# A change to a kernel

A Trainium2 kernel in raw Bass. Each change is traced through the code before it is run; then its result is given, and at the end why.

## The inputs

From the reference program:

~~~python
kernel_name = 'mk_conv_preact_d2_conv_nchw16_35c695'
~~~

The reference program's inputs, by name, type and shape:

~~~text
x: float32 [8, 16, 512, 512]
L0_conv_w_fft_real: float32 [16, 16, 3, 3, 3]
L0_conv_w_fft_imag: float32 [16, 16, 3, 3, 3]
L0_conv_rot_w: float32 [3, 16]
L0_conv_rot_b: float32 [3]
L0_conv_bn_gamma: float32 [3]
L0_conv_bn_beta: float32 [3]
L1_conv_weight: float32 [16, 16, 3, 3]
~~~

## The kernel

This version passes the check below. Parts that the changes do not touch are left out, as marked.

~~~python
from contextlib import ExitStack
import concourse.bass as bass
from concourse import mybir
F32 = mybir.dt.float32
F16 = mybir.dt.float16
ALU = mybir.AluOpType
ACT = mybir.ActivationFunctionType
AX = mybir.AxisListType
B, C, H, W = 8, 16, 512, 512
P = 128
NPIX = H * W
GROUP = 2
K3 = 27
PITCH = W // 2 + 1
TROWS = H // 4 + 1
FOUT = TROWS * PITCH
FIN = (TROWS + 1) * PITCH + 1
BANK = 512
CB = 3
CH = CB * BANK
NFULL = FOUT // CH
NCH = NFULL + 1
TAIL = FOUT - NFULL * CH
TWIN = FIN - NFULL * CH
ROWS_CH = 6
NS = 4
RING = NS * CH
STEPS = 2 * NCH
LAG = 3
BNLAG = 4
LEAD = 8
GN_EPS, BN_EPS = 1e-5, 1e-5
YS = 16.0
WS = 64.0
PXP = NPIX // P
ACHUNK = 4096
NACH = PXP * C // ACHUNK
ASLOTS = 4
_COLS = [("mask_g", 128), ("fold", 16), ("gm", 128), ("rep", 128), ("pair", 16), ("id16", 16),
         ("ones", 128), ("id0", 256), ("id1", 256), ("pmask", 2), ("row0", 1), ("rown", 1),
         ("u", 9), ("v", 9), ("cm", 4), ("sm", 3)]
COL = {}
# ... lines 43 to 46 left out
NCONST = _at
def conv_program(nc, x_pix, x_tiles, wf, rotw, small, w1band, consts, out):
    ctx = ExitStack()
    with ctx:
        def sb(name, shape, dt=F32):
            return ctx.enter_context(nc.sbuf_tensor(name, shape, dt))
        def sem(name):
            return ctx.enter_context(nc.semaphore(name))
        img = sb("img", [P, LEAD + FIN + 1])
        xy = sb("xy", [P, NS, CH])
        nat = sb("nat", [P, 2, RING + 2], F16)
        shf = sb("shf", [P, 2, 2, CH + 2], F16)
        wc = sb("wc", [P, 2, 2, 2, 2, 64], F16)
        cst = sb("cst", [P, NCONST])
        w32 = sb("w32", [P, 256])
        w132 = sb("w132", [P, 256])
        wtmp = sb("wtmp", [P, 256])
        stats = sb("stats", [P, (CB * NFULL + 2) * 6])
        gnp = sb("gnp", [P, 3, B])
        cur = sb("cur", [P, 2, 3])
# ... lines 67 to 73 left out
        zerof = sb("zerof", [P, PITCH])
        ps = ctx.enter_context(nc.psum_tensor("ps", [P, 8, 512], F32))
        taps = nc.dram_tensor("taps_scratch", [B, C, 5, 5, C], F32).ap()
        bands = nc.dram_tensor("bands_scratch", [B, P, 256], F32).ap()
        apix = img[:, 0:ASLOTS * ACHUNK].rearrange("p (s n) -> p s n", s=ASLOTS)
        o = ASLOTS * ACHUNK
# ... lines 80 to 92 left out
        def c(name, parts=P):
            a, z = COL[name]
            return cst[0:parts, a:z]
# ... lines 96 to 106 left out
        dve_step = sem("dve_step")
        x_in = [sem(f"x_in{s}") for s in range(NS)]
        w_in = sem("w_in")
        y_ready = sem("y_ready")
        hi_ready = sem("hi_ready")
        lo_ready = sem("lo_ready")
        shf_in = [sem(f"shf_in{s}") for s in range(2)]
        w_ready = sem("w_ready")
        pe_done = sem("pe_done")
        evac_done = sem("evac_done")
# ... lines 117 to 120 left out
        out_done = [sem(f"out_done{s}") for s in range(2)]
        y_raw = sem("y_raw")
        lo_part = sem("lo_part")
        row_done = sem("row_done")
        col_done = sem("col_done")
        passed = sem("passed")
        def hold(eng, signal, value):
            eng.wait_ge(signal, value)
            eng.sem_inc(passed, 1)
        block = ctx.enter_context(nc.Block())
        def step(b, layer, n):
            return b * STEPS + layer * NCH + n
        def ring(layer, r):
            return (layer * NCH + r) % NS
        def shf_count(b, layer, i, r):
            s = ring(layer, r)
            rounds = b * (STEPS // NS) + (layer * NCH) // NS + i + ((layer * NCH) % NS + r) // NS
            return rounds * (64 if s % 2 == 0 else 80) + (32, 32, 64, 80)[s]
        HALF = NCH // 2
        @block.sync
        def _(sp):
            for dst, src in ((cst[:, :], consts), (rw[:, :], rotw), (smallp[:, :], small),
                             (wfs[:, :], wf), (w132[:, :], w1band)):
                sp.dma_start(dst, src).then_inc(const_in, 16)
            with sp.Fori(0, B) as b:
                with sp.Fori(0, NACH // ASLOTS) as jj:
# ... lines 147 to 152 left out
            hold(sp, zve, Z_ZPAD)
# ... lines 154 to 161 left out
            for half in range(2):
                for r in range(2):
                    for ci in range(2):
                        g = ((half * 2 + r) * 2 + ci) * C
                        for kind in range(2):
                            row = 2 * (half if kind == 0 else 1 - half) + r
                            for dj in range(2):
                                cc = 2 * dj + ci
                                for a in range(2):
                                    m = ((kind * 2 + dj) * 2 + a) * 32
                                    src = taps[:, :, row + a, cc:cc + 2, :].rearrange("b c q o -> c b (q o)")
                                    sp.dma_start(band0[g:g + C, :, m:m + 32], src).then_inc(zdma, 16)
                                    n += 1
            hold(sp, zdma, 16 * n)
            sp.dma_start(bands.rearrange("b p m -> p b m"), band0).then_inc(zdma, 16)
            hold(sp, zdma, 16 * (n + 1))
            def load_x(b, i, r, width=CH):
                n = i * NS + r
                hold(sp, lo_ready, step(b, 0, n) + 1)
                sp.dma_start(xy[:, r, 0:width], x_tiles[b, :, bass.ds(n * CH, width)]).then_inc(x_in[r], 16)
            def make_shifted(t, layer, r, last=False):
                hold(sp, lo_ready, t + (5 if last else 6))
                hold(sp, pe_done, t + 3)
                s = ring(layer, r)
                q, base, width = s % 2, s * CH, (TAIL if last else CH) + 1
                sp.dma_start(shf[64:128, q, :, 0:width], nat[64:128, :, base:base + width]).then_inc(shf_in[q], 16)
                cuts = [0, width] if s < NS - 1 else [0, min(CH - PITCH, width // 2 if last else CH), width]
                for a, z in zip(cuts[:-1], cuts[1:]):
                    src = (base + PITCH + a) % RING
                    sp.dma_start(shf[0:64, q, :, a:z], nat[0:64, :, src:src + z - a]).then_inc(shf_in[q], 16)
            def store(b, i, r, width=CH):
                n = i * 2 + r
                hold(sp, evac_done, step(b, 1, n) + 9)
                hold(sp, out_done[r], 16 * (b * HALF + i + HALF))
                sp.dma_start(out[b, :, bass.ds(n * CH, width)], img[:, bass.ds(LEAD + n * CH, width)]
                             ).then_inc(out_done[r], 16)
            def store_late(b, k):
                n = NCH - 4 + k
                store(b, n // 2, n % 2, TAIL if n == NFULL else CH)
            with sp.Fori(0, B) as b:
                t0 = step(b, 0, 0)
                for n in range(NS):
                    load_x(b, 0, n)
                hold(sp, w_ready, 2 * b + 1)
                sp.dma_start(w32[:, :], bands[b]).then_inc(w_in, 16)
                for n in range(NS):
                    load_x(b, 1, n)
                    with sp.If(b > 0):
                        store_late(nc.s_assert_within(b - 1, 0, B - 1, skip_runtime_bounds_check_because="b > 0 here"), n)
                    make_shifted(t0 + n, 0, n)
                with sp.Fori(1, 4) as i:
                    for r in range(NS):
                        load_x(b, i + 1, r)
                        make_shifted(t0 + i * NS + r, 0, r)
                load_x(b, 5, 0)
                make_shifted(t0 + 16, 0, 0)
                load_x(b, 5, 1, TWIN)
                for n in range(17, NCH):
                    make_shifted(t0 + n, 0, n % NS, last=(n == NFULL))
                t1 = step(b, 1, 0)
                for n in range(NS):
                    make_shifted(t1 + n, 1, n)
                with sp.Fori(1, 5) as i:
                    for r in range(NS):
                        make_shifted(t1 + i * NS + r, 1, r)
                        store(b, i * 2 + r // 2 - 2, r % 2)
                make_shifted(t1 + 20, 1, 0)
                store(b, 8, 0)
                make_shifted(t1 + 21, 1, 1, last=True)
                store(b, 8, 1)
            for k in range(4):
                store_late(B - 1, k)
            for r in range(2):
                sp.wait_ge(out_done[r], 16 * (B + 1) * HALF)
        @block.tensor
        def _(pe):
            pe.sem_inc(a_gram, ASLOTS)
            pe.sem_inc(pe_done, 4)
            pe.wait_ge(a_zero, 1)
            with pe.Fori(0, B // 2) as bb:
                for h in range(2):
                    b = bb * 2 + h
                    acc = ps[:, h, 0:P]
                    pe.wait_ge(a_mask, b + 1)
                    nc.tensor.matmul(acc, zerof[:, 0:P], zerof[:, 0:P], start=True, stop=False)
                    with pe.Fori(0, NACH // ASLOTS) as jj:
                        for s in range(ASLOTS):
                            pe.wait_ge(a_in[s], 16 * (b * (NACH // ASLOTS) + jj + 1))
                            for q in range(ACHUNK // P):
                                blk = apix[:, s, q * P:(q + 1) * P]
                                mm = nc.tensor.matmul(acc, blk, blk, start=False, stop=False)
                            mm.then_inc(a_gram, 1)
                    nc.tensor.matmul(acc, zerof[:, 0:P], zerof[:, 0:P], start=False, stop=True).then_inc(zpe, 1)
            done = B
            def mm(out_, lhs, rhs, last=True):
                m = nc.tensor.matmul(out_, lhs, rhs, start=True, stop=True)
                if last:
                    m.then_inc(zpe, 1)
            pe.wait_ge(const_in, 16 * 5)
            pe.wait_ge(zve, Z_SUMS)
            for h in range(2):
                mm(ps[0:C, 2 + h, 0:512], c("fold"), gmask[:, 4 * h:4 * h + 4, :].rearrange("p b q -> p (b q)"), False)
            for b in range(B):
                mm(ps[0:C, 4, b:b + 1], sumc[:, b, :], c("ones")[:, 0:1], b == B - 1)
            pe.wait_ge(zve, Z_MOM)
            mm(ps[0:C, 4, 16:32], c("pair", C), zc[0:C, 0:16])
            pe.wait_ge(zve, Z_WA)
            for b in range(B):
                mm(ps[0:C, 4, 64 + 3 * b:67 + 3 * b], gram[:, b, :], zc[0:C, 72 + 3 * b:75 + 3 * b], b == B - 1)
            pe.wait_ge(zve, Z_FORMS)
            mm(ps[:, 5, 0:72], c("ones", C), zc[0:C, 96:168], False)
            mm(ps[:, 5, 128:152], c("rep", C), zc[0:C, 40:64])
            pe.wait_ge(zve, Z_T)
            mm(ps[0:9 * B, 6, 0:256], zt[:, :], wfs[:, :])
            def chunk(b, layer, i, r, width=CH, last=False):
                n = i * NS + r
                t = step(b, layer, n)
                s = ring(layer, r)
                pe.wait_ge(lo_ready, t + (5 if last else 6))
                pe.wait_ge(evac_done, t + 7)
                pe.wait_ge(shf_in[s % 2], shf_count(b, layer, i, r))
                for q in range((width + BANK - 1) // BANK):
                    w = min(BANK, width - q * BANK)
                    k = 0
                    for whl, xhl in ((0, 0), (1, 0), (0, 1)):
                        for dj in range(2):
                            for kind in range(2):
                                at_ = q * BANK + dj
                                tiles = shf[:, s % 2, xhl, at_:at_ + w] if kind else \
                                    nat[:, xhl, s * CH + at_:s * CH + at_ + w]
                                done = nc.tensor.matmul(
                                    ps[64 * kind:64 * kind + 64, CB * (s % 2) + q, 0:w],
                                    wc[:, layer, whl, kind, dj, :], tiles, start=(k == 0), stop=(k == 5))
                            k += 1
                done.then_inc(pe_done, 1)
            with pe.Fori(0, B) as b:
                for layer in range(2):
                    if layer == 1:
                        pe.wait_ge(st_in, b + 1)
                        nc.tensor.matmul(ps[:, 6, 0:2], c("gm"), sm[:, 2:4], start=True, stop=True).then_inc(st_pe, 1)
                    hold(pe, w_ready, 2 * b + layer + 2)
                    with pe.Fori(0, 5) as i:
                        for r in range(NS):
                            chunk(b, layer, i, r)
                    chunk(b, layer, 5, 0)
                    chunk(b, layer, 5, 1, TAIL, last=True)
        @block.scalar
        def _(act):
            act.sem_inc(evac_done, 8)
            act.wait_ge(zve, Z_VAR)
            nc.scalar.activation(zc[0:C, 64:72], zc[0:C, 32:40], ACT.Sqrt).then_inc(zac, 1)
            act.wait_ge(zve, Z_BNVAR)
            nc.scalar.activation(zc[:, 176:179], zc[:, 172:175], ACT.Sqrt).then_inc(zac, 1)
            act.wait_ge(zve, Z_ANGLE)
            nc.scalar.activation(zc[:, 232:240], zc[:, 224:232], ACT.Tanh).then_inc(zac, 1)
            act.wait_ge(zve, Z_COSARG)
            nc.scalar.activation(zc[:, 248:256], zc[:, 240:248], ACT.Sin).then_inc(zac, 1)
            act.wait_ge(zve, Z_PHASE)
            nc.scalar.activation(zc[:, 272:288], zc[:, 256:272], ACT.Sin).then_inc(zac, 1)
            def round_hi(b, layer, i, r, width=CH):
                t = step(b, layer, i * NS + r)
                s = ring(layer, r)
                act.wait_ge(y_ready, t + 1)
                act.wait_ge(pe_done, t + 1)
                nc.scalar.activation(nat[:, 0, s * CH:s * CH + width], xy[:, s, 0:width], ACT.Identity
                                     ).then_inc(hi_ready, 1)
            def evacuate(b, layer, i, r, width=CH):
                n = i * 2 + r
                t = step(b, layer, n)
                if layer == 0:
                    act.wait_ge(out_done[r], 16 * (b * HALF + i + 1))
                act.wait_ge(pe_done, t + 5)
                banks = ps[:, CB * r:CB * r + CB, :].rearrange("p a b -> p (a b)")
                nc.scalar.activation(img[:, bass.ds(LEAD + n * CH, width)], banks[:, 0:width], ACT.Identity,
                                     bias=cur[:, layer, 0:1], scale=1.0 / (YS * WS)).then_inc(evac_done, 1)
            def evacuate_n(b, layer, n):
                evacuate(b, layer, n // 2, n % 2, TAIL if n == NFULL else CH)
            with act.Fori(0, B) as b:
                for layer in range(2):
                    for n in range(NS):
                        round_hi(b, layer, 0, n)
                        if n >= LAG:
                            evacuate_n(b, layer, n - LAG)
                        elif layer == 0:
                            with act.If(b > 0):
                                evacuate_n(nc.s_assert_within(b - 1, 0, B - 1, skip_runtime_bounds_check_because="b > 0 here"),
                                           1, NCH - LAG + n)
                    with act.Fori(1, 5) as i:
                        for r in range(NS):
                            round_hi(b, layer, i, r)
                            evacuate(b, layer, i * 2 + (r + 1) // 2 - 2, (r + 1) % 2)
                    for n in (20, 21):
                        round_hi(b, layer, 5, n % NS, TWIN if n == NFULL else CH)
                        evacuate_n(b, layer, n - LAG)
                    if layer == 0:
                        for n in range(NCH - LAG, NCH):
                            evacuate_n(b, 0, n)
                        act.wait_ge(st_var, b + 1)
                        nc.scalar.activation(sm[:, 8:9], sm[:, 7:8], ACT.Sqrt).then_inc(st_std, 1)
            for n in range(NCH - LAG, NCH):
                evacuate_n(B - 1, 1, n)
        @block.vector
        def _(ve):
            V = nc.vector
            ve.sem_inc(a_sum, ASLOTS)
            ve.sem_inc(a_mask, 2)
            ve.sem_inc(lo_ready, 4)
            ve.sem_inc(w_ready, 1)
            ve.sem_inc(out_done[0], 16 * HALF)
            ve.sem_inc(out_done[1], 16 * HALF)
            V.memset(zero[:, :], 0.0)
            V.memset(zerof[:, :], 0.0).then_inc(a_zero, 1)
            V.memset(img[:, LEAD + FOUT:], 0.0).then_inc(dve_step, 1)
            ve.wait_ge(const_in, 16 * 5)
            with ve.Fori(0, B // 2) as bb:
                for h in range(2):
                    b = bb * 2 + h
                    with ve.Fori(0, NACH // ASLOTS) as jj:
                        for s in range(ASLOTS):
                            ve.wait_ge(a_in[s], 16 * (b * (NACH // ASLOTS) + jj + 1))
                            V.tensor_reduce(psums[:, b, bass.ds(jj * ASLOTS + s, 1), :].rearrange("p j c -> p (j c)"),
                                            apix[:, s, :].rearrange("p (k c) -> p c k", c=C),
# ... lines 384 to 387 left out
            count = [0]
            def link(ins):
                count[0] += 1
                ins.then_inc(zve, 1)
                ve.wait_ge(zve, count[0])
                return count[0]
            pe_steps = [B]
            act_steps = [0]
            def after_pe():
                pe_steps[0] += 1
                ve.wait_ge(zpe, pe_steps[0])
            def after_act():
                act_steps[0] += 1
                ve.wait_ge(zac, act_steps[0])
            def at(k, n):
                assert k == n, (k, n)
# ... lines 404 to 425 left out
            def newton(inv, std, var, tmp):
                link(V.reciprocal(inv, std))
                link(V.tensor_tensor(tmp, inv, inv, ALU.mult))
                link(V.tensor_tensor(tmp, tmp, var, ALU.mult))
                link(V.tensor_scalar(tmp, tmp, -0.5, 1.5, ALU.mult, ALU.add))
                link(V.tensor_tensor(inv, inv, tmp, ALU.mult))
# ... lines 432 to 452 left out
            def bo(a):
                return a.rearrange("p (b o) -> p b o", o=3)
            def ob(a):
                return a.rearrange("p (b o) -> p o b", o=3)
# ... lines 457 to 513 left out
            at(link(V.tensor_copy(tapsb, ps[0:9 * B, 6, 0:256])), Z_TAPS)
            V.tensor_scalar(w132[:, :], w132[:, :], WS, None, ALU.mult).then_inc(dve_step, 1)
            ve.wait_ge(dve_step, 2)
            PER_IMAGE = 1 + 2 + 2 + 4 + 2 + 7 + 2
            mark = [0]
            def chain(ins, b):
                mark[0] += 1
                ins.then_inc(dve_step, 1)
                ve.wait_ge(dve_step, b * PER_IMAGE + mark[0] + 2)
            def weights(b, layer, w):
                chain(V.scalar_tensor_tensor(wtmp[:, :], c("id0" if layer == 0 else "id1"), cur[:, layer, 2:3], w,
                                             ALU.mult, ALU.add), b)
                hi = wc[:, layer, 0].rearrange("p a b m -> p (a b m)")
                lo = wc[:, layer, 1].rearrange("p a b m -> p (a b m)")
                chain(V.tensor_copy(hi, wtmp[:, :]), b)
                V.tensor_tensor(lo, wtmp[:, :], hi, ALU.subtract).then_inc(w_ready, 1)
            def normalize(dst, src, layer):
                return V.tensor_scalar(dst, src, cur[:, layer, 0:1], cur[:, layer, 1:2], ALU.subtract, ALU.mult)
            def split_lo(b, layer, i, r, width=CH):
                t = step(b, layer, i * NS + r)
                s = ring(layer, r)
                ve.wait_ge(hi_ready, t + 1)
                lo = V.tensor_tensor(nat[:, 1, s * CH:s * CH + width], xy[:, s, 0:width],
                                     nat[:, 0, s * CH:s * CH + width], ALU.subtract)
                if s == 0:
                    lo.then_inc(lo_part, 1)
                    ve.wait_ge(lo_part, b * 11 + layer * 6 + i + 1)
                    V.tensor_copy(nat[:, :, RING:RING + 1], nat[:, :, 0:1]).then_inc(lo_ready, 1)
                else:
                    lo.then_inc(lo_ready, 1)
            def y0(b, i, r, first=False, last=False):
                n = i * NS + r
                width, rows = (TWIN, 5) if last else (CH, ROWS_CH)
                ve.wait_ge(x_in[r], 16 * (b * (6 if r < 2 else 5) + i + 1))
                normalize(xy[:, r, 0:width], xy[:, r, 0:width], 0).then_inc(y_raw, 1)
                ve.wait_ge(y_raw, b * NCH + n + 1)
                if first:
                    V.tensor_copy(xy[:, r, 1:PITCH], zerof[:, 1:PITCH])
                if last:
                    V.tensor_copy(xy[:, r, TAIL + 1:TAIL + PITCH], zerof[:, 1:PITCH])
                edge = xy[:, r, bass.ds(n * (ROWS_CH * PITCH - CH), (rows - 1) * PITCH + 1)]
                V.tensor_copy(edge[:, 0:(rows - 1) * PITCH + 1:PITCH], zero[:, 0:rows]).then_inc(y_ready, 1)
            def mask_row(b, first):
                at_ = LEAD + (0 if first else FOUT - PITCH)
                V.tensor_scalar(img[:, at_:at_ + PITCH], img[:, at_:at_ + PITCH],
                                c("row0" if first else "rown"), None, ALU.mult).then_inc(row_done, 1)
                hold(ve, row_done, 2 * b + (1 if first else 2))
            def sum_x1(b, n, last=False):
                width, rows = (TAIL, 4) if last else (CH, ROWS_CH)
                ve.wait_ge(evac_done, step(b, 0, n) + 9)
                if last:
                    mask_row(b, False)
                pairs = img[:, bass.ds(LEAD - 1 + n * (ROWS_CH * PITCH), rows * PITCH)].rearrange(
                    "p (k s) -> p k s", s=PITCH)[:, :, 0:2]
                V.tensor_tensor(pairs, pairs, c("pmask").unsqueeze(1).to_broadcast([P, rows, 2]),
                                ALU.mult).then_inc(col_done, 1)
                ve.wait_ge(col_done, b * NCH + n + 1)
                for k in range((width + BANK - 1) // BANK):
                    w = min(BANK, width - BANK * k)
                    ins = V.bn_stats(stats[:, bass.ds((n * CB + k) * 6, 6)],
                                     img[:, bass.ds(LEAD + n * CH + BANK * k, w)])
                return ins
            def y1(b, i, r, width=CH):
                n = i * NS + r
                s = ring(1, r)
                ve.wait_ge(lo_ready, step(b, 1, n) + 1)
                normalize(xy[:, s, 0:width], img[:, bass.ds(LEAD + n * CH, width)], 1).then_inc(y_ready, 1)
            with ve.Fori(0, B) as b:
                mark[0] = 0
                chain(V.tensor_copy(cur[:, 0, :], gnp[:, :, bass.ds(b, 1)].rearrange("p f b -> p (f b)")), b)
                y0(b, 0, 0, first=True)
                y0(b, 0, 1)
                split_lo(b, 0, 0, 0)
                ve.wait_ge(w_in, 16 * (b + 1))
                weights(b, 0, w32[:, :])
                split_lo(b, 0, 0, 1)
                for n in (2, 3):
                    y0(b, 0, n)
                    split_lo(b, 0, 0, n)
                ve.wait_ge(evac_done, step(b, 0, 0) + 9)
                mask_row(b, True)
                with ve.Fori(1, 5) as i:
                    for r in range(NS):
                        y0(b, i, r)
                        sum_x1(b, (i - 1) * NS + r)
                        split_lo(b, 0, i, r)
                y0(b, 5, 0)
                sum_x1(b, 16)
                split_lo(b, 0, 5, 0)
                y0(b, 5, 1, last=True)
                sum_x1(b, 17)
                split_lo(b, 0, 5, 1, TWIN)
                for n in range(18, NFULL):
                    sum_x1(b, n)
                mark[0] += 1
                sum_x1(b, NFULL, last=True).then_inc(dve_step, 1)
# ... lines 610 to 635 left out
                weights(b, 1, w132[:, :])
                per_image = mark[0]
                for n in range(1, 3):
                    y1(b, 0, n + 1)
                    split_lo(b, 1, 0, n)
                y1(b, 1, 0)
                split_lo(b, 1, 0, 3)
                with ve.Fori(1, 5) as i:
                    for r in range(NS):
                        y1(b, i + (r + 1) // NS, (r + 1) % NS)
                        split_lo(b, 1, i, r)
                y1(b, 5, 1, TWIN)
                split_lo(b, 1, 5, 0)
                split_lo(b, 1, 5, 1, TWIN)
            assert per_image == PER_IMAGE, (per_image, PER_IMAGE)
Z_ZPAD = 1
Z_SUMS = 2
Z_MOM = Z_SUMS + 4 + 16
Z_VAR = Z_MOM + 4
Z_WA = Z_VAR + 5 + 3 + 3
Z_FORMS = Z_WA + 1 + 6 + 1
Z_BNVAR = Z_FORMS + 2 + 2 + 3 + 2 + 3 + 2 + 2
Z_ANGLE = Z_BNVAR + 5 + 1 + 3 + 1
Z_COSARG = Z_ANGLE + 1
Z_PHASE = Z_COSARG + 2
Z_T = Z_PHASE + 10 + 6 + 18
Z_TAPS = Z_T + 1
def constants():
    import numpy as np
    k = np.zeros((P, NCONST), np.float32)
    def put(name, a):
        lo, hi = COL[name]
        a = np.asarray(a, np.float32)
        k[0:a.shape[0], lo:hi] = a.reshape(a.shape[0], hi - lo)
# ... lines 670 to 681 left out
    for kind in range(2):
# ... lines 683 to 702 left out
    put("cm", np.tile(np.abs(fs)[:, None] == np.arange(4), (2, 1)))
    put("sm", np.tile((np.abs(fs)[:, None] == np.arange(1, 4)) * np.sign(fs)[:, None], (2, 1)))
# ... lines 705 to 710 left out
    rows = np.zeros((B, 4, 2, C, TROWS + 1, PITCH), np.float32)
# ... lines 712 to 732 left out
def kernel(x, L0_conv_w_fft_real, L0_conv_w_fft_imag, L0_conv_rot_w, L0_conv_rot_b, L0_conv_bn_gamma,
# ... lines 734 to 740 left out
    args = [nc.dram_tensor(name, a.shape, F32, kind="ExternalInput").ap() for name, a in arrays.items()]
    out = nc.dram_tensor("out", (B, P, FOUT), F32, kind="ExternalOutput").ap()
# ... lines 743 to 747 left out
~~~

## The check

Each version is built for the chip and then run in the instruction-level simulator with its race detector on. The run must end, and the outputs must be finite and agree with the reference within bounds. A version can fail by a data race, a semaphore race, a deadlock, NaN or inf, wrong values, a read of memory that it has not written, or a refusal by the build. The simulator fills memory that was never written with NaN and refuses most reads of bytes that still belong to an earlier tile.

## Change 1, to the kernel above

~~~diff
--- before.py
+++ after.py
@@ -16,18 +16,22 @@
 FOUT = TROWS * PITCH
 FIN = (TROWS + 1) * PITCH + 1
 BANK = 512
-CB = 3
+CB = 2
 CH = CB * BANK
 NFULL = FOUT // CH
 NCH = NFULL + 1
 TAIL = FOUT - NFULL * CH
 TWIN = FIN - NFULL * CH
-ROWS_CH = 6
-NS = 4
+ROWS_CH = 4
+NS = 6
 RING = NS * CH
+NP = 3
 STEPS = 2 * NCH
-LAG = 3
-BNLAG = 4
+THIRD = NCH // NP
+AHEAD = 5
+LAG = 5
+SUM_LAG = 7
+PRIMED = 8
 LEAD = 8
 GN_EPS, BN_EPS = 1e-5, 1e-5
 YS = 16.0
@@ -53,15 +57,14 @@
         def sem(name):
             return ctx.enter_context(nc.semaphore(name))
         img = sb("img", [P, LEAD + FIN + 1])
-        xy = sb("xy", [P, NS, CH])
         nat = sb("nat", [P, 2, RING + 2], F16)
-        shf = sb("shf", [P, 2, 2, CH + 2], F16)
+        shf = sb("shf", [P, NS, 2, CH + 2], F16)
         wc = sb("wc", [P, 2, 2, 2, 2, 64], F16)
         cst = sb("cst", [P, NCONST])
         w32 = sb("w32", [P, 256])
         w132 = sb("w132", [P, 256])
         wtmp = sb("wtmp", [P, 256])
-        stats = sb("stats", [P, (CB * NFULL + 2) * 6])
+        stats = sb("stats", [P, (CB * NFULL + 1) * 6])
         gnp = sb("gnp", [P, 3, B])
         cur = sb("cur", [P, 2, 3])
         sm = sb("sm", [P, 32])
@@ -75,8 +78,9 @@
         ps = ctx.enter_context(nc.psum_tensor("ps", [P, 8, 512], F32))
         taps = nc.dram_tensor("taps_scratch", [B, C, 5, 5, C], F32).ap()
         bands = nc.dram_tensor("bands_scratch", [B, P, 256], F32).ap()
-        apix = img[:, 0:ASLOTS * ACHUNK].rearrange("p (s n) -> p s n", s=ASLOTS)
-        o = ASLOTS * ACHUNK
+        o = LEAD + AHEAD * CH
+        apix = img[:, o:o + ASLOTS * ACHUNK].rearrange("p (s n) -> p s n", s=ASLOTS)
+        o += ASLOTS * ACHUNK
         psums = img[:, o:o + B * NACH * C].rearrange("p (b j c) -> p b j c", b=B, j=NACH)
         o += B * NACH * C
         gmask = img[:, o:o + B * P].rearrange("p (b q) -> p b q", b=B)
@@ -110,7 +114,7 @@
         y_ready = sem("y_ready")
         hi_ready = sem("hi_ready")
         lo_ready = sem("lo_ready")
-        shf_in = [sem(f"shf_in{s}") for s in range(2)]
+        shf_in = [sem(f"shf_in{s}") for s in range(NS)]
         w_ready = sem("w_ready")
         pe_done = sem("pe_done")
         evac_done = sem("evac_done")
@@ -118,7 +122,7 @@
         st_pe = sem("st_pe")
         st_var = sem("st_var")
         st_std = sem("st_std")
-        out_done = [sem(f"out_done{s}") for s in range(2)]
+        out_done = [sem(f"out_done{s}") for s in range(NP)]
         y_raw = sem("y_raw")
         lo_part = sem("lo_part")
         row_done = sem("row_done")
@@ -128,15 +132,16 @@
             eng.wait_ge(signal, value)
             eng.sem_inc(passed, 1)
         block = ctx.enter_context(nc.Block())
-        def step(b, layer, n):
-            return b * STEPS + layer * NCH + n
+        def step(b, layer, i, r):
+            return b * STEPS + layer * NCH + i * NS + r
         def ring(layer, r):
             return (layer * NCH + r) % NS
-        def shf_count(b, layer, i, r):
-            s = ring(layer, r)
-            rounds = b * (STEPS // NS) + (layer * NCH) // NS + i + ((layer * NCH) % NS + r) // NS
-            return rounds * (64 if s % 2 == 0 else 80) + (32, 32, 64, 80)[s]
-        HALF = NCH // 2
+        def rounds(b, layer, i, r):
+            return b * (STEPS // NS) + i + (layer * NCH + r) // NS
+        def width_of(n):
+            return TAIL if n == NFULL else CH
+        def first_of(b):
+            return nc.s_assert_within(b - 1, 0, B - 1, skip_runtime_bounds_check_because="b > 0 here")
         @block.sync
         def _(sp):
             for dst, src in ((cst[:, :], consts), (rw[:, :], rotw), (smallp[:, :], small),
@@ -150,6 +155,9 @@
                         hold(sp, a_sum, k + 1)
                         sp.dma_start(apix[:, s, :], x_pix[b, :, bass.ds((jj * ASLOTS + s) * ACHUNK, ACHUNK)]
                                      ).then_inc(a_in[s], 16)
+            for n in range(AHEAD):
+                sp.dma_start(img[:, LEAD + n * CH:LEAD + (n + 1) * CH], x_tiles[0, :, n * CH:(n + 1) * CH]
+                             ).then_inc(x_in[n], 16)
             hold(sp, zve, Z_ZPAD)
             sp.dma_start(taps.rearrange("b c p q o -> (b c) (p q o)"), zpad).then_inc(zdma, 16)
             hold(sp, zdma, 16)
@@ -176,67 +184,70 @@
             sp.dma_start(bands.rearrange("b p m -> p b m"), band0).then_inc(zdma, 16)
             hold(sp, zdma, 16 * (n + 1))
             def load_x(b, i, r, width=CH):
+                hold(sp, out_done[r % NP], 16 * (b * THIRD + i * 2 + r // NP + 1))
                 n = i * NS + r
-                hold(sp, lo_ready, step(b, 0, n) + 1)
-                sp.dma_start(xy[:, r, 0:width], x_tiles[b, :, bass.ds(n * CH, width)]).then_inc(x_in[r], 16)
-            def make_shifted(t, layer, r, last=False):
-                hold(sp, lo_ready, t + (5 if last else 6))
-                hold(sp, pe_done, t + 3)
+                sp.dma_start(img[:, bass.ds(LEAD + n * CH, width)], x_tiles[b, :, bass.ds(n * CH, width)]
+                             ).then_inc(x_in[r % NS], 16)
+            def make_shifted(b, layer, i, r, last=False):
+                hold(sp, lo_ready, step(b, layer, i, r) + (1 if last else 2))
                 s = ring(layer, r)
-                q, base, width = s % 2, s * CH, (TAIL if last else CH) + 1
-                sp.dma_start(shf[64:128, q, :, 0:width], nat[64:128, :, base:base + width]).then_inc(shf_in[q], 16)
+                base, width = s * CH, (TAIL if last else CH) + 1
+                sp.dma_start(shf[64:128, s, :, 0:width], nat[64:128, :, base:base + width]).then_inc(shf_in[s], 16)
                 cuts = [0, width] if s < NS - 1 else [0, min(CH - PITCH, width // 2 if last else CH), width]
                 for a, z in zip(cuts[:-1], cuts[1:]):
                     src = (base + PITCH + a) % RING
-                    sp.dma_start(shf[0:64, q, :, a:z], nat[0:64, :, src:src + z - a]).then_inc(shf_in[q], 16)
+                    sp.dma_start(shf[0:64, s, :, a:z], nat[0:64, :, src:src + z - a]).then_inc(shf_in[s], 16)
             def store(b, i, r, width=CH):
-                n = i * 2 + r
-                hold(sp, evac_done, step(b, 1, n) + 9)
-                hold(sp, out_done[r], 16 * (b * HALF + i + HALF))
+                hold(sp, evac_done, step(b, 1, i, r) + 1 + PRIMED)
+                hold(sp, out_done[r % NP], 16 * (b * THIRD + i * 2 + r // NP + THIRD))
+                n = i * NS + r
                 sp.dma_start(out[b, :, bass.ds(n * CH, width)], img[:, bass.ds(LEAD + n * CH, width)]
-                             ).then_inc(out_done[r], 16)
+                             ).then_inc(out_done[r % NP], 16)
             def store_late(b, k):
-                n = NCH - 4 + k
-                store(b, n // 2, n % 2, TAIL if n == NFULL else CH)
+                n = NCH - LAG + k
+                store(b, 0, n, width_of(n))
             with sp.Fori(0, B) as b:
-                t0 = step(b, 0, 0)
-                for n in range(NS):
-                    load_x(b, 0, n)
                 hold(sp, w_ready, 2 * b + 1)
                 sp.dma_start(w32[:, :], bands[b]).then_inc(w_in, 16)
+                with sp.If(b > 0):
+                    for n in range(AHEAD):
+                        load_x(first_of(b) + 1, 0, n)
                 for n in range(NS):
-                    load_x(b, 1, n)
                     with sp.If(b > 0):
-                        store_late(nc.s_assert_within(b - 1, 0, B - 1, skip_runtime_bounds_check_because="b > 0 here"), n)
-                    make_shifted(t0 + n, 0, n)
+                        if n < LAG:
+                            store_late(first_of(b), n)
+                    load_x(b, 0, n + AHEAD)
+                    make_shifted(b, 0, 0, n)
                 with sp.Fori(1, 4) as i:
                     for r in range(NS):
-                        load_x(b, i + 1, r)
-                        make_shifted(t0 + i * NS + r, 0, r)
-                load_x(b, 5, 0)
-                make_shifted(t0 + 16, 0, 0)
-                load_x(b, 5, 1, TWIN)
-                for n in range(17, NCH):
-                    make_shifted(t0 + n, 0, n % NS, last=(n == NFULL))
-                t1 = step(b, 1, 0)
+                        load_x(b, i, r + AHEAD)
+                        make_shifted(b, 0, i, r)
+                for n in range(24, NCH):
+                    if n + AHEAD < NCH:
+                        load_x(b, 0, n + AHEAD, CH if n + AHEAD < NFULL else TWIN)
+                    make_shifted(b, 0, 0, n, last=(n == NFULL))
                 for n in range(NS):
-                    make_shifted(t1 + n, 1, n)
+                    make_shifted(b, 1, 0, n)
+                    if n >= LAG:
+                        store(b, 0, n - LAG)
                 with sp.Fori(1, 5) as i:
                     for r in range(NS):
-                        make_shifted(t1 + i * NS + r, 1, r)
-                        store(b, i * 2 + r // 2 - 2, r % 2)
-                make_shifted(t1 + 20, 1, 0)
-                store(b, 8, 0)
-                make_shifted(t1 + 21, 1, 1, last=True)
-                store(b, 8, 1)
-            for k in range(4):
+                        make_shifted(b, 1, i, r)
+                        if r >= LAG:
+                            store(b, i, r - LAG)
+                        else:
+                            store(b, i - 1, r + NS - LAG)
+                for n in range(30, NCH):
+                    make_shifted(b, 1, 0, n, last=(n == NFULL))
+                    store(b, 0, n - LAG)
+            for k in range(LAG):
                 store_late(B - 1, k)
-            for r in range(2):
-                sp.wait_ge(out_done[r], 16 * (B + 1) * HALF)
+            for r in range(NP):
+                sp.wait_ge(out_done[r], 16 * (B + 1) * THIRD)
         @block.tensor
         def _(pe):
             pe.sem_inc(a_gram, ASLOTS)
-            pe.sem_inc(pe_done, 4)
+            pe.sem_inc(pe_done, NS)
             pe.wait_ge(a_zero, 1)
             with pe.Fori(0, B // 2) as bb:
                 for h in range(2):
@@ -274,12 +285,11 @@
             pe.wait_ge(zve, Z_T)
             mm(ps[0:9 * B, 6, 0:256], zt[:, :], wfs[:, :])
             def chunk(b, layer, i, r, width=CH, last=False):
-                n = i * NS + r
-                t = step(b, layer, n)
+                t = step(b, layer, i, r)
                 s = ring(layer, r)
-                pe.wait_ge(lo_ready, t + (5 if last else 6))
-                pe.wait_ge(evac_done, t + 7)
-                pe.wait_ge(shf_in[s % 2], shf_count(b, layer, i, r))
+                pe.wait_ge(lo_ready, t + (1 if last else 2))
+                pe.wait_ge(evac_done, t + 1 - NP + PRIMED)
+                pe.wait_ge(shf_in[s], (48 if s == NS - 1 else 32) * (rounds(b, layer, i, r) + 1))
                 for q in range((width + BANK - 1) // BANK):
                     w = min(BANK, width - q * BANK)
                     k = 0
@@ -287,10 +297,10 @@
                         for dj in range(2):
                             for kind in range(2):
                                 at_ = q * BANK + dj
-                                tiles = shf[:, s % 2, xhl, at_:at_ + w] if kind else \
+                                tiles = shf[:, s, xhl, at_:at_ + w] if kind else \
                                     nat[:, xhl, s * CH + at_:s * CH + at_ + w]
                                 done = nc.tensor.matmul(
-                                    ps[64 * kind:64 * kind + 64, CB * (s % 2) + q, 0:w],
+                                    ps[64 * kind:64 * kind + 64, CB * (s % NP) + q, 0:w],
                                     wc[:, layer, whl, kind, dj, :], tiles, start=(k == 0), stop=(k == 5))
                             k += 1
                 done.then_inc(pe_done, 1)
@@ -303,11 +313,11 @@
                     with pe.Fori(0, 5) as i:
                         for r in range(NS):
                             chunk(b, layer, i, r)
-                    chunk(b, layer, 5, 0)
-                    chunk(b, layer, 5, 1, TAIL, last=True)
+                    for n in range(30, NCH):
+                        chunk(b, layer, 0, n, width_of(n), last=(n == NFULL))
         @block.scalar
         def _(act):
-            act.sem_inc(evac_done, 8)
+            act.sem_inc(evac_done, PRIMED)
             act.wait_ge(zve, Z_VAR)
             nc.scalar.activation(zc[0:C, 64:72], zc[0:C, 32:40], ACT.Sqrt).then_inc(zac, 1)
             act.wait_ge(zve, Z_BNVAR)
@@ -319,59 +329,57 @@
             act.wait_ge(zve, Z_PHASE)
             nc.scalar.activation(zc[:, 272:288], zc[:, 256:272], ACT.Sin).then_inc(zac, 1)
             def round_hi(b, layer, i, r, width=CH):
-                t = step(b, layer, i * NS + r)
+                t = step(b, layer, i, r)
                 s = ring(layer, r)
                 act.wait_ge(y_ready, t + 1)
-                act.wait_ge(pe_done, t + 1)
-                nc.scalar.activation(nat[:, 0, s * CH:s * CH + width], xy[:, s, 0:width], ACT.Identity
+                hold(act, pe_done, t + 1)
+                nc.scalar.activation(nat[:, 0, s * CH:s * CH + width],
+                                     img[:, bass.ds(LEAD + (i * NS + r) * CH, width)], ACT.Identity
                                      ).then_inc(hi_ready, 1)
             def evacuate(b, layer, i, r, width=CH):
-                n = i * 2 + r
-                t = step(b, layer, n)
-                if layer == 0:
-                    act.wait_ge(out_done[r], 16 * (b * HALF + i + 1))
-                act.wait_ge(pe_done, t + 5)
-                banks = ps[:, CB * r:CB * r + CB, :].rearrange("p a b -> p (a b)")
-                nc.scalar.activation(img[:, bass.ds(LEAD + n * CH, width)], banks[:, 0:width], ACT.Identity,
-                                     bias=cur[:, layer, 0:1], scale=1.0 / (YS * WS)).then_inc(evac_done, 1)
-            def evacuate_n(b, layer, n):
-                evacuate(b, layer, n // 2, n % 2, TAIL if n == NFULL else CH)
+                hold(act, pe_done, step(b, layer, i, r) + 1 + NS)
+                at_ = CB * (ring(layer, r) % NP)
+                banks = ps[:, at_:at_ + CB, :].rearrange("p a b -> p (a b)")
+                nc.scalar.activation(img[:, bass.ds(LEAD + (i * NS + r) * CH, width)], banks[:, 0:width],
+                                     ACT.Identity, bias=cur[:, layer, 0:1], scale=1.0 / (YS * WS)
+                                     ).then_inc(evac_done, 1)
             with act.Fori(0, B) as b:
                 for layer in range(2):
                     for n in range(NS):
                         round_hi(b, layer, 0, n)
                         if n >= LAG:
-                            evacuate_n(b, layer, n - LAG)
+                            evacuate(b, layer, 0, n - LAG)
                         elif layer == 0:
                             with act.If(b > 0):
-                                evacuate_n(nc.s_assert_within(b - 1, 0, B - 1, skip_runtime_bounds_check_because="b > 0 here"),
-                                           1, NCH - LAG + n)
+                                evacuate(first_of(b), 1, 0, NCH - LAG + n, width_of(NCH - LAG + n))
                     with act.Fori(1, 5) as i:
                         for r in range(NS):
                             round_hi(b, layer, i, r)
-                            evacuate(b, layer, i * 2 + (r + 1) // 2 - 2, (r + 1) % 2)
-                    for n in (20, 21):
-                        round_hi(b, layer, 5, n % NS, TWIN if n == NFULL else CH)
-                        evacuate_n(b, layer, n - LAG)
+                            if r >= LAG:
+                                evacuate(b, layer, i, r - LAG)
+                            else:
+                                evacuate(b, layer, i - 1, r + NS - LAG)
+                    for n in range(30, NCH):
+                        round_hi(b, layer, 0, n, TWIN if n == NFULL else CH)
+                        evacuate(b, layer, 0, n - LAG)
                     if layer == 0:
                         for n in range(NCH - LAG, NCH):
-                            evacuate_n(b, 0, n)
+                            evacuate(b, 0, 0, n, width_of(n))
                         act.wait_ge(st_var, b + 1)
                         nc.scalar.activation(sm[:, 8:9], sm[:, 7:8], ACT.Sqrt).then_inc(st_std, 1)
             for n in range(NCH - LAG, NCH):
-                evacuate_n(B - 1, 1, n)
+                evacuate(B - 1, 1, 0, n, width_of(n))
         @block.vector
         def _(ve):
             V = nc.vector
             ve.sem_inc(a_sum, ASLOTS)
             ve.sem_inc(a_mask, 2)
-            ve.sem_inc(lo_ready, 4)
             ve.sem_inc(w_ready, 1)
-            ve.sem_inc(out_done[0], 16 * HALF)
-            ve.sem_inc(out_done[1], 16 * HALF)
+            for r in range(NP):
+                ve.sem_inc(out_done[r], 16 * THIRD)
             V.memset(zero[:, :], 0.0)
             V.memset(zerof[:, :], 0.0).then_inc(a_zero, 1)
-            V.memset(img[:, LEAD + FOUT:], 0.0).then_inc(dve_step, 1)
+            V.memset(img[:, 0:LEAD], 0.0).then_inc(dve_step, 1)
             ve.wait_ge(const_in, 16 * 5)
             with ve.Fori(0, B // 2) as bb:
                 for h in range(2):
@@ -513,7 +521,6 @@
             after_pe()
             at(link(V.tensor_copy(tapsb, ps[0:9 * B, 6, 0:256])), Z_TAPS)
             V.tensor_scalar(w132[:, :], w132[:, :], WS, None, ALU.mult).then_inc(dve_step, 1)
-            ve.wait_ge(dve_step, 2)
             PER_IMAGE = 1 + 2 + 2 + 4 + 2 + 7 + 2
             mark = [0]
             def chain(ins, b):
@@ -530,43 +537,47 @@
             def normalize(dst, src, layer):
                 return V.tensor_scalar(dst, src, cur[:, layer, 0:1], cur[:, layer, 1:2], ALU.subtract, ALU.mult)
             def split_lo(b, layer, i, r, width=CH):
-                t = step(b, layer, i * NS + r)
                 s = ring(layer, r)
-                ve.wait_ge(hi_ready, t + 1)
-                lo = V.tensor_tensor(nat[:, 1, s * CH:s * CH + width], xy[:, s, 0:width],
+                ve.wait_ge(hi_ready, step(b, layer, i, r) + 1)
+                lo = V.tensor_tensor(nat[:, 1, s * CH:s * CH + width],
+                                     img[:, bass.ds(LEAD + (i * NS + r) * CH, width)],
                                      nat[:, 0, s * CH:s * CH + width], ALU.subtract)
                 if s == 0:
                     lo.then_inc(lo_part, 1)
-                    ve.wait_ge(lo_part, b * 11 + layer * 6 + i + 1)
+                    ve.wait_ge(lo_part, rounds(b, layer, i, r) + 1)
                     V.tensor_copy(nat[:, :, RING:RING + 1], nat[:, :, 0:1]).then_inc(lo_ready, 1)
                 else:
                     lo.then_inc(lo_ready, 1)
-            def y0(b, i, r, first=False, last=False):
+            def y0(b, i, r, width=CH):
+                ve.wait_ge(x_in[r % NS], 16 * (b * (6 if r % NS < 3 else 5) + i + r // NS + 1))
+                chunk = img[:, bass.ds(LEAD + (i * NS + r) * CH, width)]
+                normalize(chunk, chunk, 0).then_inc(y_raw, 1)
+            def zero_edge(b, i, r, last=False):
                 n = i * NS + r
-                width, rows = (TWIN, 5) if last else (CH, ROWS_CH)
-                ve.wait_ge(x_in[r], 16 * (b * (6 if r < 2 else 5) + i + 1))
-                normalize(xy[:, r, 0:width], xy[:, r, 0:width], 0).then_inc(y_raw, 1)
+                rows = 3 if last else ROWS_CH
                 ve.wait_ge(y_raw, b * NCH + n + 1)
-                if first:
-                    V.tensor_copy(xy[:, r, 1:PITCH], zerof[:, 1:PITCH])
+                if type(n) is int and n == 0:
+                    V.tensor_copy(img[:, LEAD + 1:LEAD + PITCH], zerof[:, 1:PITCH])
                 if last:
-                    V.tensor_copy(xy[:, r, TAIL + 1:TAIL + PITCH], zerof[:, 1:PITCH])
-                edge = xy[:, r, bass.ds(n * (ROWS_CH * PITCH - CH), (rows - 1) * PITCH + 1)]
+                    V.tensor_copy(img[:, LEAD + FOUT + 1:LEAD + FOUT + PITCH], zerof[:, 1:PITCH])
+                edge = img[:, bass.ds(LEAD + n * (ROWS_CH * PITCH), (rows - 1) * PITCH + 1)]
                 V.tensor_copy(edge[:, 0:(rows - 1) * PITCH + 1:PITCH], zero[:, 0:rows]).then_inc(y_ready, 1)
             def mask_row(b, first):
                 at_ = LEAD + (0 if first else FOUT - PITCH)
                 V.tensor_scalar(img[:, at_:at_ + PITCH], img[:, at_:at_ + PITCH],
                                 c("row0" if first else "rown"), None, ALU.mult).then_inc(row_done, 1)
                 hold(ve, row_done, 2 * b + (1 if first else 2))
-            def sum_x1(b, n, last=False):
-                width, rows = (TAIL, 4) if last else (CH, ROWS_CH)
-                ve.wait_ge(evac_done, step(b, 0, n) + 9)
+            def mask_columns(b, i, r, last=False):
+                ve.wait_ge(evac_done, step(b, 0, i, r) + 1 + PRIMED)
                 if last:
                     mask_row(b, False)
-                pairs = img[:, bass.ds(LEAD - 1 + n * (ROWS_CH * PITCH), rows * PITCH)].rearrange(
+                rows = 2 if last else ROWS_CH
+                pairs = img[:, bass.ds(LEAD - 1 + (i * NS + r) * (ROWS_CH * PITCH), rows * PITCH)].rearrange(
                     "p (k s) -> p k s", s=PITCH)[:, :, 0:2]
                 V.tensor_tensor(pairs, pairs, c("pmask").unsqueeze(1).to_broadcast([P, rows, 2]),
                                 ALU.mult).then_inc(col_done, 1)
+            def sum_x1(b, i, r, width=CH):
+                n = i * NS + r
                 ve.wait_ge(col_done, b * NCH + n + 1)
                 for k in range((width + BANK - 1) // BANK):
                     w = min(BANK, width - BANK * k)
@@ -574,39 +585,38 @@
                                      img[:, bass.ds(LEAD + n * CH + BANK * k, w)])
                 return ins
             def y1(b, i, r, width=CH):
-                n = i * NS + r
-                s = ring(1, r)
-                ve.wait_ge(lo_ready, step(b, 1, n) + 1)
-                normalize(xy[:, s, 0:width], img[:, bass.ds(LEAD + n * CH, width)], 1).then_inc(y_ready, 1)
+                chunk = img[:, bass.ds(LEAD + (i * NS + r) * CH, width)]
+                normalize(chunk, chunk, 1).then_inc(y_ready, 1)
+            def step0(b, i, r, last=False):
+                mask_columns(b, i, r - SUM_LAG)
+                y0(b, i, r, TWIN if last else CH)
+                sum_x1(b, i, r - SUM_LAG)
+                zero_edge(b, i, r, last)
+                split_lo(b, 0, i, r - 1)
             with ve.Fori(0, B) as b:
                 mark[0] = 0
                 chain(V.tensor_copy(cur[:, 0, :], gnp[:, :, bass.ds(b, 1)].rearrange("p f b -> p (f b)")), b)
-                y0(b, 0, 0, first=True)
-                y0(b, 0, 1)
-                split_lo(b, 0, 0, 0)
-                ve.wait_ge(w_in, 16 * (b + 1))
-                weights(b, 0, w32[:, :])
-                split_lo(b, 0, 0, 1)
-                for n in (2, 3):
+                for n in range(SUM_LAG):
                     y0(b, 0, n)
-                    split_lo(b, 0, 0, n)
-                ve.wait_ge(evac_done, step(b, 0, 0) + 9)
+                    if n > 0:
+                        split_lo(b, 0, 0, n - 1)
+                    zero_edge(b, 0, n)
+                    if n == 1:
+                        ve.wait_ge(w_in, 16 * (b + 1))
+                        weights(b, 0, w32[:, :])
+                ve.wait_ge(evac_done, step(b, 0, 0, 0) + 1 + PRIMED)
                 mask_row(b, True)
-                with ve.Fori(1, 5) as i:
-                    for r in range(NS):
-                        y0(b, i, r)
-                        sum_x1(b, (i - 1) * NS + r)
-                        split_lo(b, 0, i, r)
-                y0(b, 5, 0)
-                sum_x1(b, 16)
-                split_lo(b, 0, 5, 0)
-                y0(b, 5, 1, last=True)
-                sum_x1(b, 17)
-                split_lo(b, 0, 5, 1, TWIN)
-                for n in range(18, NFULL):
-                    sum_x1(b, n)
+                with ve.Fori(0, 4) as i:
+                    for r in range(SUM_LAG, SUM_LAG + NS):
+                        step0(b, i, r)
+                step0(b, 0, 31)
+                step0(b, 0, 32, last=True)
+                split_lo(b, 0, 0, NFULL, TWIN)
+                for n in range(NCH - SUM_LAG, NCH):
+                    mask_columns(b, 0, n, last=(n == NFULL))
+                    ins = sum_x1(b, 0, n, width_of(n))
                 mark[0] += 1
-                sum_x1(b, NFULL, last=True).then_inc(dve_step, 1)
+                ins.then_inc(dve_step, 1)
                 hold(ve, dve_step, b * PER_IMAGE + mark[0] + 2)
                 chain(V.bn_aggr(sm[:, 2:4], stats[:, :]), b)
                 V.scalar_tensor_tensor(sm[:, 3:4], sm[:, 2:3], sm[:, 2:3], sm[:, 3:4], ALU.mult, ALU.add
@@ -633,20 +643,21 @@
                 y1(b, 0, 0)
                 y1(b, 0, 1)
                 split_lo(b, 1, 0, 0)
+                y1(b, 0, 2)
+                split_lo(b, 1, 0, 1)
                 weights(b, 1, w132[:, :])
                 per_image = mark[0]
-                for n in range(1, 3):
+                for n in range(2, NS):
                     y1(b, 0, n + 1)
                     split_lo(b, 1, 0, n)
-                y1(b, 1, 0)
-                split_lo(b, 1, 0, 3)
                 with ve.Fori(1, 5) as i:
                     for r in range(NS):
-                        y1(b, i + (r + 1) // NS, (r + 1) % NS)
+                        y1(b, i, r + 1)
                         split_lo(b, 1, i, r)
-                y1(b, 5, 1, TWIN)
-                split_lo(b, 1, 5, 0)
-                split_lo(b, 1, 5, 1, TWIN)
+                for n in range(30, NCH):
+                    if n < NFULL:
+                        y1(b, 0, n + 1, TWIN if n + 1 == NFULL else CH)
+                    split_lo(b, 1, 0, n, TWIN if n == NFULL else CH)
             assert per_image == PER_IMAGE, (per_image, PER_IMAGE)
 Z_ZPAD = 1
 Z_SUMS = 2
~~~

### Trace

1. The diff, in order.
- Constants: CB 2, CH 1024, ROWS_CH 4, NS 6, NP 3, AHEAD 5, LAG 5, SUM_LAG 7, PRIMED 8.
- Buffers: `xy` is dropped, `shf` has six slots, `stats` holds 65 records. Setup scratch in `img` starts at LEAD + 5120.
- Semaphores: six `shf_in`, three `out_done`; `step` and `rounds` are redefined.
- SP: five early loads, `load_x` into `img`, `make_shifted` without its `pe_done` hold, and new store order.
- PE: waits, the `shf` slot and bank `CB * (s % NP)`.
- ACT: reads `img`; evacuation lags by 5.
- DVE: memset of `img[:, 0:LEAD]`, one `dve_step` wait removed, `y0` split from `zero_edge`, masks split from sums, `y1` in place.

2. Shapes. PITCH = 257, FOUT = 33153, FIN = 33411, so NFULL = 32, NCH = 33, TAIL = 385, TWIN = 643, STEPS = 66 and THIRD = 11. Statistics need 64 + 1 = 65 records, which matches. SBUF shrinks: `xy` frees 24576 bytes, `shf` grows from 12304 to 24624, and `nat` keeps RING = 6144.

3. Do four row edges per chunk stay inside it? Chunk n has edges at offset 4n + 257k. For n = 31, k = 3 this is 895, below 1024. Chunk 32 has 128, 385 and 642, all below 643. The masks use pairs ending at those offsets; the last pair reaches FOUT, and its slice ends at 33417 of 33420. The pair at LEAD-1 for n = 0 reads the new memset.

4. Is `img` beyond FOUT still zero for layer 1 once its memset is gone? The last `zero_edge` writes FOUT+1 to FOUT+256 from `zerof`, and its edges write 33153 and 33410. Evacuation stops at FOUT. So all of FOUT..FIN-1 is zero when layer 0 ends, for every image, as before.

5. Ring and shift. Slot = step mod 6, and 66 is a multiple of 6. Slot 5 reads `nat` up to index 6144, the copied column. Its cuts 0, 767, 1025 give sources 5377..6143 and 0..257. The last chunk is slot 2 in layer 0 and slot 5 in layer 1; the latter cuts 0, 193, 386, hence three DMAs. `shf_in` of 48 or 32 times `rounds + 1` matches: 11 uses per image, and layer 1 chunk 32 gives (33+32)//6 = 10, the eleventh.

6. `make_shifted` lost `hold(sp, pe_done, t + 3)`. Can it overwrite `shf` still read by PE step t-6? It holds `lo_ready` t+2 (last: t+1). That split waited `hi_ready`, whose ACT instruction held `pe_done` t+1 with six primed, so PE step t-6 is complete. The same chain covers `nat`, because PE t-6 and t-7 waited for their shift DMAs. Ordered.

7. PSUM. Step t uses banks 2(t mod 3) and the next, 0..5. PE waits `evac_done` t+6, with 8 primed: steps through t-3 are evacuated. The statistics matmul has bank 6. The Trainium skill says that two engines on one bank and quadrant collide; this wait keeps them apart.

8. `x_in` counts. Residues 0, 1, 2 get 6 loads and the rest 5, matching `r % NS < 3`. Can loads n and n+6 be in flight together on one semaphore? The skill warns that partial increments can mix. Load n+6 follows `make_shifted(n)`, which needed `lo_ready` for n+1 and thus a finished `y0(n)`. Closed. Stores hold the previous full count on their own `out_done`, so those serialize too; the final 16·9·11 equals priming plus 88 stores.

9. Overwriting `img`. Load n holds `out_done[n%3]` at 16(11b + n//3 + 1), with 11 units primed: the store of chunk n in image b-1 has landed. Layer 0 evacuation of n follows PE n, which needs `lo_ready` n+1, so both readers of chunk n finished. `y1` in place follows mask and sum on DVE; ACT waits `y_ready`, and `split_lo` waits `hi_ready`. The WAW from normalize to `zero_edge` has the `y_raw` wait, and mask to sum has `col_done`.

10. Setup aliasing. Early loads fill `img` 8..5127 and `apix` begins at 5128: disjoint. The scratch after `gmask` starts near 23560; its remaining sizes are partly left out, so the total is not formed. At b = 0, load of chunk 5 hits `apix`, and both holds pass on priming. SP has already held `zdma` for the bands, whose source is computed at the end of the DVE chain through Z_TAPS. The hold linking them is in the left-out lines 154 to 161; DVE in turn waited for `zpe` and `zac`. What remains on DVE is `w132`, separate memory.

11. Removed `ve.wait_ge(dve_step, 2)`: the first chain waits 0 + 1 + 2 = 3, covering the memset, `w132` and the copy into `cur`. `mark` still gets one increment for the sums.

12. Deadlock at an image start. SP loads chunks 0..4 (their stores were issued earlier), then `store_late(0)` needs evacuation 28, which ACT issues after `round_hi(0)`, which needs `y0(0)`: loaded. Iteration n needs `y0(n)` for n up to 4: loaded. `load_x(n+5)` precedes `make_shifted(n)`. DVE `y0(6)` needs `make_shifted(0)`, hence split 1, done at its n = 2. `w_in` waits on `w_ready` 2b+1, already reached.

13. Deadlock mid-image. `step0` for n = 20 waits evacuation 13, issued after `round_hi(18)`; `y_ready` has reached 19. `y0(20)` needs `make_shifted(14)`, hence split 15; splits through 18 are done. Split 19 needs `round_hi(19)`, after evacuation 14 and PE 13; PE 14 needs lo 15. At the end, `step0(32)` sums 25, and the loop handles 26..32. Layer 1: `y1` runs 0..32 once each, splits 0..32, stores n-5 with 28..32 late. No cycle.

14. `load_x(first_of(b) + 1, ...)`: does the builder see index 8 of `x_tiles`? The value is really 1..7, since b-1 is at most 6. If the declared bound 0..7 replaced the known range, the sum could read as 8. The code does not show which; this remains a small doubt about the build, not a fault at run time.

15. Weighing. The riskiest new accesses are the `shf` write without its own PE wait, closed by `hold(act, pe_done, t + 1)` behind `hi_ready`, and the x load into live `img`, closed by the `out_done` hold. Counts, banks, edges and order agree. Residual doubt lies in the range of `first_of(b) + 1` and the unseen scratch. The forecast is a pass.

Verdict before the run: it passes the check (chance of passing: 80 in 100).

### Result

The version passed the check.

## Why change 1 passed

A near version read memory that it had not written, or went out of bounds:

~~~text
RuntimeError: Attempt to read data for sbuf tensor stats (id: 14) accessed memory that's partially uninitialized
~~~

From that version to this one:

~~~diff
--- before.py
+++ after.py
@@ -65,5 +65,5 @@
         w132 = sb("w132", [P, 256])
         wtmp = sb("wtmp", [P, 256])
-        stats = sb("stats", [P, (CB * NFULL + 2) * 6])
+        stats = sb("stats", [P, (CB * NFULL + 1) * 6])
         gnp = sb("gnp", [P, 3, B])
         cur = sb("cur", [P, 2, 3])
@@ -333,10 +333,10 @@
                 s = ring(layer, r)
                 act.wait_ge(y_ready, t + 1)
-                act.wait_ge(pe_done, t + 1)
+                hold(act, pe_done, t + 1)
                 nc.scalar.activation(nat[:, 0, s * CH:s * CH + width],
                                      img[:, bass.ds(LEAD + (i * NS + r) * CH, width)], ACT.Identity
                                      ).then_inc(hi_ready, 1)
             def evacuate(b, layer, i, r, width=CH):
-                act.wait_ge(pe_done, step(b, layer, i, r) + 1 + NS)
+                hold(act, pe_done, step(b, layer, i, r) + 1 + NS)
                 at_ = CB * (ring(layer, r) % NP)
                 banks = ps[:, at_:at_ + CB, :].rearrange("p a b -> p (a b)")
~~~

The version passed. The place that breaks most easily is the size of `stats`, because `V.bn_aggr(sm[:, 2:4], stats[:, :])` reads the whole tensor, so every record must have been written.

With CB = 2, `FOUT` = 33153 gives NFULL = 32 and TAIL = 385. `sum_x1` writes two six-value records for each of 32 full chunks and `(385 + 511) // 512` = 1 for the tail: 65. The line `stats = sb("stats", [P, (CB * NFULL + 1) * 6])` allocates exactly 65 records, 390 columns.

The near version kept `+ 2`, so it had 66 records, 396 columns, and nothing wrote the last six. Its message names `stats` as "partially uninitialized"; `bn_aggr` is the printed instruction that reads the tensor whole.

In the kernel before the change, the same `+ 2` was right: CB = 3 gives NFULL = 21 and TAIL = 897, hence two tail records and 65 in all.

The deciding rule, that unwritten memory may as a rule not be read, comes from the check and the message; the counts come from the code. What a chip would do with the extra record is not run.

The trace in hindsight. The forecast was right. Step 2 decided it: "64 + 1 = 65 records, which matches" closes the near version's fault, though step 15 ranked the `shf` write and the x load as riskier.

Step 13 is false in "after evacuation 14": ACT issues `round_hi(18)`, evacuation 13, `round_hi(19)`, then evacuation 14, so `round_hi(19)` follows evacuation 13. Its `pe_done` value 20, less 6 primed, does give PE steps through 13, and the absence of a cycle stands.

Step 10 rested on left-out lines for the scratch and its holds. Step 14 was a guess about the builder's range for `first_of(b) + 1`; the pass settles that the build accepts it.

To carry over. When a change alters chunk width, recount the records that the full chunks and the tail write, and compare the sum with the allocated size wherever an aggregate reads the whole tensor, as `bn_aggr` does here.
